# A change to a kernel

A Trainium2 kernel in Tile. Each change is traced through the code before it is run; then its result is given, and at the end why.

## The inputs

The reference program's inputs, by name, type and shape:

~~~text
x: float32 [3125, 256]
src: int32 [53125]
dst: int32 [53125]
edge_attr_8: float32 [53125, 8]
L0_gnn_Wq: float32 [256, 256]
L0_gnn_Wk: float32 [256, 256]
L0_gnn_Wv: float32 [256, 256]
L0_gnn_Wo: float32 [256, 256]
L0_ffn_sW1: float32 [256, 256]
L0_ffn_sb1: float32 [256]
L0_ffn_sW2: float32 [256, 128]
L0_ffn_sb2: float32 [128]
L0_ffn_sW3: float32 [128, 256]
L0_ffn_sb3: float32 [256]
L0_ffn_eW1: float32 [4, 256, 128]
L0_ffn_eb1: float32 [4, 128]
L0_ffn_eW2: float32 [4, 128, 64]
L0_ffn_eb2: float32 [4, 64]
L0_ffn_eW3: float32 [4, 64, 256]
L0_ffn_eb3: float32 [4, 256]
L0_ffn_gW: float32 [256, 4]
L0_ffn_gb: float32 [4]
L1_gnn_W_in: float32 [256, 256]
L1_gnn_b_in: float32 [256]
L1_gnn_W_agg: float32 [3, 256, 256]
L1_gnn_W_self: float32 [3, 256, 256]
L1_gnn_b_hid: float32 [3, 256]
L1_gnn_W_out: float32 [256, 256]
L1_gnn_b_out: float32 [256]
L1_ffn_Wr: float32 [256, 8]
L1_ffn_br: float32 [8]
L1_ffn_ln_g: float32 [8, 256]
L1_ffn_ln_b: float32 [8, 256]
L1_ffn_W1: float32 [8, 256, 1024]
L1_ffn_b1: float32 [8, 1024]
L1_ffn_W2: float32 [8, 1024, 256]
L1_ffn_b2: float32 [8, 256]
L2_gnn_W: float32 [256, 256]
L2_gnn_b: float32 [256]
L2_ffn_Wr: float32 [256, 8]
L2_ffn_br: float32 [8]
L2_ffn_W1: float32 [8, 256, 256]
L2_ffn_b1: float32 [8, 256]
L2_ffn_g1: float32 [8, 256]
L2_ffn_be1: float32 [8, 256]
L2_ffn_m1: float32 [8, 256]
L2_ffn_v1: float32 [8, 256]
L2_ffn_W2: float32 [8, 256, 256]
L2_ffn_b2: float32 [8, 256]
L2_ffn_g2: float32 [8, 256]
L2_ffn_be2: float32 [8, 256]
L2_ffn_m2: float32 [8, 256]
L2_ffn_v2: float32 [8, 256]
L2_ffn_Wo: float32 [8, 256, 256]
L2_ffn_bo: float32 [8, 256]
L3_gnn_W_self: float32 [256, 256]
L3_gnn_W_neigh: float32 [256, 256]
L3_gnn_b: float32 [256]
L3_ffn_W_fx: float32 [256, 512]
L3_ffn_b_fx: float32 [512]
L3_ffn_W_x: float32 [256, 512]
L3_ffn_b_x: float32 [512]
L3_ffn_W_slice: float32 [64, 64]
L3_ffn_b_slice: float32 [64]
L3_ffn_W_q: float32 [64, 64]
L3_ffn_W_k: float32 [64, 64]
L3_ffn_W_v: float32 [64, 64]
L3_ffn_W_out: float32 [512, 256]
L3_ffn_b_out: float32 [256]
L3_ffn_temperature: float32 [1, 8, 1, 1]
~~~

## The kernel

This version passes the check below. Parts that the changes do not touch are left out, as marked.

~~~python
import math
from contextlib import ExitStack, contextmanager
import concourse.bass as bass
import concourse.tile as tile
from concourse import mybir
from concourse.bass import ds
# ... lines 7 to 12 stand in the diff
ALU = mybir.AluOpType
AX = mybir.AxisListType
DVE = mybir.EngineType.DVE
PSUM = bass.MemoryType.PSUM
DRAM = bass.MemoryType.DRAM
N, D = 3125, 256
P, T = 125, 25
E = 53125
J = E // P
# ... lines 22 to 26 left out
H, HD = 8, 32
BIG = 1.0e30
EPS = 1.0e-5
GROUPS = [(0, 4), (4, 4), (8, 4), (12, 4), (16, 3), (19, 3), (22, 3)]
SLOT = 4480
GN = 5
GT = P // GN
G = T * GT
# ... lines 35 to 40 stand in the diff
EB = -(-N // BLK)
DX = D + 4
R_TOKEN, R_TOP, R_SECOND, R_FIRST = D, D + 1, D + 2, D + 3
ROWS = 1280
@with_exitstack
def gnn_ffn_kernel(ctx: ExitStack, tc: tile.TileContext, a, out: bass.AP):
    nc = tc.nc
    data_dep = mybir.DependencyInfo(mybir.DependencyClass.Sync, mybir.DependencyReason.DATA)
    const = ctx.enter_context(tc.tile_pool(name="const", bufs=1))
    wpools = []
    dram = ctx.enter_context(tc.tile_pool(name="dram", bufs=1, space=DRAM))
    ident = const.tile([128, 128], F32, name="ident")
    make_identity(nc, ident)
    iota = const.tile([128, CH], F32, name="iota")
    nc.gpsimd.iota(iota, pattern=[[1, CH]], base=0, channel_multiplier=0,
                   allow_small_or_imprecise_dtypes=True)
    ones = const.tile([128, 128], F32, name="ones")
    nc.vector.memset(ones, 1.0)
    ones_h = const.tile([3, 128], BF16, name="ones_h")
    nc.vector.memset(ones_h, 1.0)
    ident_h = const.tile([128, 128], BF16, name="ident_h")
    nc.vector.tensor_copy(ident_h, ident)
    pcol = const.tile([128, 1], F32, name="pcol")
    nc.gpsimd.iota(pcol, pattern=[[0, 1]], base=0, channel_multiplier=1,
                   allow_small_or_imprecise_dtypes=True)
# ... lines 66 to 71 stand in the diff
    @contextmanager
    def weights(name):
        with tc.tile_pool(name="w" + name, bufs=2) as p:
            wpools.append(p)
            yield
            wpools.pop()
    def slot():
        return wpools[-1].tile([128, SLOT], F32, name="wslot", tag="wslot")
    def rows(*names):
        t = wpools[-1].tile([1, 16], F32, name="wrows", tag="wrows")
        got, at = [], 0
        for name in names:
# ... lines 84 to 86 left out
            got.append(t[:, at:at + n])
            at += n
        return got
    def bias_rows(*names):
# ... lines 91 to 93 left out
        got, at = [], 0
        for name in names:
            n = a[name].shape[-1]
            nc.scalar.dma_start(v[:, at:at + n], a[name].to_broadcast([3, n]))
            got.append(t[:, at:at + n])
# ... lines 99 to 104 left out
        return got
    def spread(name):
        n = a[name].shape[-1]
        t = wpools[-1].tile([P, 8], F32, name="wspread", tag="wspread")
        nc.scalar.dma_start(t[:, :n], a[name].to_broadcast([P, n]))
        return t[:, :n]
    class Packer:
        def __init__(self):
            self.t, self.at = slot(), 0
        def put(self, ap, rows_, shape):
# ... lines 115 to 120 left out
            elif len(shape) == 3:
# ... lines 122 to 129 left out
    def evacuate(dst, src):
        turn[0] ^= 1
        if turn[0]:
            nc.vector.tensor_copy(dst, src)
        else:
            nc.scalar.copy(dst, src)
    def normalize(pool, dst, src, n, tag):
        st = pool.tile([P, 4, 6], F32, name="st" + tag)
        mv = pool.tile([P, 4, 2], F32, name="mv" + tag)
        rs = pool.tile([P, 4], F32, name="rs" + tag)
        for i in range(n):
            nc.vector.bn_stats(st[:, i, :], src[:, i, :])
            nc.vector.bn_aggr(mv[:, i, :], st[:, i, :])
        nc.vector.tensor_scalar(rs[:, :n], mv[:, :n, 1], EPS, None, ALU.add)
        nc.scalar.activation(rs[:, :n], rs[:, :n], AF.Sqrt)
        nc.vector.reciprocal(rs[:, :n], rs[:, :n])
        for i in range(n):
            nc.vector.tensor_scalar(dst[:, i, :], src[:, i, :], mv[:, i, 0:1], rs[:, i:i + 1],
                                    ALU.subtract, ALU.mult)
    def transposed(psum, dst, src, n):
        for k in range(2):
            ps = psum.tile([128, 512], F32, name="tr")
# ... lines 152 to 158 stand in the diff
            nc.tensor.matmul(ps, ones_h[:, :ps.shape[0]], bias, start=True, stop=False)
        for i, (l, r) in enumerate(terms):
            nc.tensor.matmul(ps, l, r, start=(bias is None and i == 0), stop=(i == last))
    def quotient(q, r, key, qi, off):
        nc.vector.tensor_scalar(qi, key, 1.0 / P, None, ALU.mult)
        nc.vector.tensor_copy(q, qi)
        for op, add in ((ALU.is_lt, ALU.subtract), (ALU.is_ge, ALU.add)):
            nc.vector.scalar_tensor_tensor(r, q, -float(P), key, ALU.mult, ALU.add)
            nc.vector.tensor_scalar(off, r, 0.0 if op == ALU.is_lt else float(P), None, op)
            nc.vector.tensor_tensor(q, q, off, add)
        nc.vector.scalar_tensor_tensor(r, q, -float(P), key, ALU.mult, ALU.add)
    def clear_slots(pool):
# ... lines 171 to 173 left out
        for e in range(8):
            xs_fill.append(nc.scalar.dma_start(
                xs_d[e * EB * BLK:(e + 1) * EB * BLK, :].rearrange("(p r) d -> p (r d)", p=128)
                .rearrange("p (h d) -> p h d", d=DX),
                nothing.unsqueeze(1).to_broadcast([128, EB * BLK // 128, DX])))
        xs_fill.append(nc.scalar.dma_start(
            xs_d[8 * EB * BLK:, :].rearrange("(p r) d -> p r d", p=128),
            nothing.unsqueeze(1).to_broadcast([128, BLK // 128, DX])))
    def fan(ap):
        return ap.rearrange("p i q -> p (i q)")
    mid = ctx.enter_context(tc.tile_pool(name="mid", bufs=1))
# ... lines 185 to 187 left out
    flag = mid.tile([1, 1], I32, name="flag")
    ways = {}
    def chunk_tiles(pool):
# ... lines 191 to 197 left out
        ways["forward"] = (rec_c[:, F_ROW, :], src_c, tile_c)
        ways["backward"] = (back_c[:, 1, :], dst_c, back_tile_c)
    def edge_pass(table, acc, pool, psum, way="forward", weighted=False, counted=False):
# ... lines 201 to 203 left out
        for c0 in range(0, CH, 8):
# ... lines 205 to 207 left out
            for c in range(c0, c0 + 8):
# ... lines 209 to 214 left out
                ps = psum.tile([P, 512], F32, name="agg", bufs=4)
# ... lines 216 to 226 left out
                to = acc[:, ds(at[c - c0], 1), :].rearrange("p a d -> p (a d)")
                nc.vector.tensor_add(to, to, ps[:, :n])
    def scatter(name, table, pos, rec, after=None):
# ... lines 230 to 244 left out
    def rank(pool, psum, dig, nb, pos, before, zeros, tiles=None):
# ... lines 246 to 251 left out
        ps = psum.tile([128, 512], F32, name="tr")
# ... lines 253 to 281 left out
    def attention_sorted(both):
        rec_c, back_c = ways["rec"], ways["back_rec"]
        _, src_c, tile_c = ways["forward"]
# ... lines 285 to 295 left out
        with ExitStack() as es:
            sp = es.enter_context(tc.tile_pool(name="sort", bufs=1))
            psum = es.enter_context(tc.tile_pool(name="ps_sort", bufs=2, space=PSUM))
            before = sp.tile([128, 128], F32, name="before")
# ... lines 300 to 312 left out
            off = sp.tile([P, J], F32, name="off")
# ... lines 314 to 321 left out
            with ExitStack() as e2:
# ... lines 323 to 325 left out
                for t0, n in GROUPS:
                    ln = qp.tile([P, 4, D], F32, name="ln")
                    normalize(qp, ln, x[:, t0:t0 + n, :], n, "a")
                    lt = qp.tile([128, 2, 4, P], F32, name="lt")
                    transposed(psum, lt, ln, n)
                    qkv = qp.tile([P, 3, 4, D], F32, name="qkv")
                    for i in range(n):
# ... lines 333 to 336 left out
                        nc.scalar.activation(qkv[:, 0, i, :], p1[:, 0:D], AF.Copy,
                                             scale=float(HD) ** 0.5)
# ... lines 339 to 342 left out
            with ExitStack() as e2:
                gp = e2.enter_context(tc.tile_pool(name="gath", bufs=8))
                rp = e2.enter_context(tc.tile_pool(name="rank_a", bufs=2))
                pos = rp.tile([P, J], F32, name="pos", bufs=1)
                nc.vector.memset(pos, 0.0)
                steps = rank(rp, psum, row, P, pos, before, zeros)
# ... lines 349 to 383 left out
            with ExitStack() as e2:
                rp = e2.enter_context(tc.tile_pool(name="rank_b", bufs=2))
# ... lines 386 to 431 left out
            ps = psum.tile([128, 512], F32, name="tr")
# ... lines 433 to 446 left out
                p1 = psum.tile([128, 512], F32, name="tr")
# ... lines 448 to 460 left out
                p2 = psum.tile([128, 512], F32, name="tr")
                nc.tensor.transpose(p2[:, :H], came, ident[:H, :H])
                got = fp.tile([128, H], F32, name="got", bufs=2)
# ... lines 464 to 490 left out
        with ExitStack() as es:
            fp = es.enter_context(tc.tile_pool(name="turn", bufs=1))
# ... lines 493 to 504 left out
                    ps = psum.tile([128, 512], F32, name="tr")
# ... lines 506 to 531 left out
                at = ap.tile([128, 2, 4, P], F32, name="at")
                transposed(psum, at, ao, n)
                for i in range(n):
                    po = psum.tile([P, D], F32, name="po")
                    product(po, [(at[:, k, i, :], wo[:, k, :]) for k in range(2)])
                    nc.vector.tensor_add(x[:, t0 + i, :], x[:, t0 + i, :], po)
    def gates(pool, psum, lt, n, wg, bias, ne, top):
        ps = psum.tile([P, 512], F32, name="tr")
# ... lines 540 to 547 left out
        def normed(v):
            nc.vector.tensor_reduce(red, v, AX.X, ALU.add)
            nc.vector.reciprocal(red, red)
            nc.vector.tensor_mul(v, v, over(red))
# ... lines 552 to 581 left out
        ps = psum.tile([128, 512], F32, name="tr")
# ... lines 583 to 616 left out
                ln = pool.tile([P, 4, D], F32, name="ln")
                normalize(pool, ln, x[:, t0:t0 + n, :], n, "a")
                lt = pool.tile([128, 2, 4, P], F32, name="lt")
# ... lines 620 to 624 left out
                    ps = psum.tile([128, 512], F32, name="tr")
# ... lines 626 to 644 left out
                    ps = psum.tile([128, 512], F32, name="tr")
# ... lines 646 to 651 left out
                    po = psum.tile([P, D], F32, name="po")
# ... lines 653 to 655 left out
    def convolutions_by_edge():
# ... lines 657 to 659 left out
        w_self = [wp.put(kk(a["W_self"][l]), 128, (2, D)) for l in range(3)]
# ... lines 661 to 663 left out
        with ExitStack() as es:
            pool = es.enter_context(tc.tile_pool(name="conv", bufs=2))
# ... lines 666 to 673 left out
                ln = pool.tile([P, 4, D], F32, name="ln")
                normalize(pool, ln, x[:, t0:t0 + n, :], n, "a")
                lt = pool.tile([128, 2, 4, P], F32, name="lt")
                transposed(psum, lt, ln, n)
                for i in range(n):
                    po = psum.tile([P, D], F32, name="po")
# ... lines 680 to 682 left out
            for l, bias in enumerate((b0, b1, b2)):
# ... lines 684 to 691 left out
                for t0, n in GROUPS:
                    for i in range(n):
                        nc.scalar.activation(acc[:, t0 + i, :D], acc[:, t0 + i, :D], AF.Copy,
                                             scale=inv[:, t0 + i:t0 + i + 1])
                    at = pool.tile([128, 2, 4, P], F32, name="at")
                    transposed(psum, at, acc[:, t0:t0 + n, :], n)
                    ht = pool.tile([128, 2, 4, P], F32, name="lt")
                    transposed(psum, ht, h[:, t0:t0 + n, :], n)
                    for i in range(n):
                        po = psum.tile([P, D], F32, name="po")
                        product(po, [(at[:, k, i, :], w_agg[l][:, k, :]) for k in range(2)]
                                + [(ht[:, k, i, :], w_self[l][:, k, :]) for k in range(2)], bias)
# ... lines 704 to 706 left out
                    else:
                        ht = pool.tile([128, 2, 4, P], F32, name="lt")
                        transposed(psum, ht, h[:, t0:t0 + n, :], n)
                        for i in range(n):
                            po = psum.tile([P, D], F32, name="po")
                            product(po, [(ht[:, k, i, :], w_out[:, k, :]) for k in range(2)], b_out)
                            nc.vector.tensor_add(x[:, t0 + i, :], x[:, t0 + i, :], po)
    class Router:
        NE = 8
        def __init__(self, big, pool, psum):
# ... lines 717 to 733 left out
            nc.scalar.dma_start(self.br, a["br1"].to_broadcast([P, ne]))
            self.before = pool.tile([P, P], F32, name="r_before", bufs=1)
            nc.vector.tensor_scalar(self.before, iota[:P, :P], pcol[:P], None, ALU.is_gt)
            self.start = pool.tile([P, ne], F32, name="r_start", bufs=1)
            nc.vector.tensor_scalar(self.start, iota[:P, :ne], float(EB * BLK), None, ALU.mult)
        def each(self, name, n):
# ... lines 740 to 746 stand in the diff
            self.at[t0] = (ln, l2)
        def gated(self, t0, n):
            pool, psum, ne = self.pool, self.psum, self.NE
            ln, l2 = self.at[t0]
            lt = pool.tile([128, 2, 4, P], F32, name="r_lt", bufs=1)
            transposed(psum, lt, ln, n)
            ps = psum.tile([P, 512], F32, name="tr")
            for i in range(n):
                product(ps[:, i * ne:(i + 1) * ne], [(lt[:, k, i, :], self.wr[:, k, :]) for k in range(2)])
            g, first, cmp_ = self.each("g", n), self.each("rank", n), self.each("cmp", n)
            red = pool.tile([P, 4], F32, name="r_red")[:, :n]
            def over(v, m=ne):
                return v.unsqueeze(2).to_broadcast([P, n, m])
            nc.vector.tensor_tensor(g, ps[:, :n * ne].rearrange("p (i e) -> p i e", e=ne),
                                    self.br.unsqueeze(1).to_broadcast([P, n, ne]), ALU.add)
            nc.vector.tensor_reduce(red, g, AX.X, ALU.max)
            nc.vector.tensor_sub(g, g, over(red))
            nc.scalar.activation(g, g, AF.Exp)
            nc.vector.tensor_reduce(red, g, AX.X, ALU.add)
            nc.vector.reciprocal(red, red)
            nc.vector.tensor_mul(g, g, over(red))
            nc.vector.memset(first, 0.0)
            for e in range(ne):
                v = g[:, :, e:e + 1]
                if e:
                    nc.vector.tensor_tensor(cmp_[:, :, :e], v.to_broadcast([P, n, e]), g[:, :, :e],
                                            ALU.is_gt)
                nc.vector.tensor_tensor(cmp_[:, :, e:], v.to_broadcast([P, n, ne - e]), g[:, :, e:],
                                        ALU.is_ge)
                nc.vector.tensor_add(first, first, cmp_)
            sel = self.each("sel", n)
            top, second = self.each("top", n), self.each("second", n)
            nc.vector.tensor_scalar(sel, first, 2.5, None, ALU.is_lt)
            nc.vector.tensor_scalar(top, first, 1.5, None, ALU.is_lt)
            nc.vector.tensor_sub(second, sel, top)
            nc.vector.tensor_mul(g, g, sel)
            nc.vector.tensor_reduce(red, g, AX.X, ALU.add)
            nc.vector.reciprocal(red, red)
            nc.vector.tensor_mul(g, g, over(red))
            run = self.each("run", n)
            for i in range(n):
                nc.vector.tensor_copy(run[:, i, :], self.count)
                nc.vector.tensor_add(self.count, self.count, sel[:, i, :])
            self.at[t0] = (l2, g, sel, run, (top, second))
        def placed(self, t0, n):
            pool, psum, ne = self.pool, self.psum, self.NE
            l2, g, sel, run, masks = self.at[t0]
            ps = psum.tile([P, 512], F32, name="tr")
            to = ps[:, :n * ne].rearrange("p (i e) -> p i e", e=ne)
            nc.tensor.matmul(ps[:, :n * ne], self.before, fan(sel), start=True, stop=False)
            nc.tensor.matmul(ps[:, :n * ne], ones[:P, :P], fan(run), start=False, stop=True)
            gt = turned_gates(pool, psum, g, n, ne)
            slot_, cmp_ = self.each("slot", n), self.each("cmp2", n)
            nc.vector.tensor_tensor(slot_, to, self.start.unsqueeze(1).to_broadcast([P, n, ne]), ALU.add)
            slots = pool.tile([P, 4], F32, name="r_slots")[:, :n]
            for s in range(2):
                nc.vector.tensor_mul(cmp_, slot_, masks[s])
                nc.vector.tensor_reduce(slots, cmp_, AX.X, ALU.add)
                nc.vector.tensor_copy(self.pos[s][:, t0:t0 + n], slots)
                nc.vector.tensor_mul(cmp_, g, masks[s])
                nc.vector.tensor_reduce(l2[:, :n, R_TOP + s], cmp_, AX.X, ALU.add)
            nc.vector.tensor_tensor(cmp_, masks[0], iota[:P, :ne].unsqueeze(1).to_broadcast([P, n, ne]),
                                    ALU.mult)
            nc.vector.tensor_reduce(l2[:, :n, R_FIRST], cmp_, AX.X, ALU.add)
            nc.vector.tensor_copy(l2[:, :n, R_TOKEN], self.token[:, t0:t0 + n])
            for i in range(n):
                for s in range(2):
                    st = nc.gpsimd.indirect_dma_start(
                        out=xs_d, in_=l2[:, i, :], in_offset=None,
                        out_offset=bass.IndirectOffsetOnAxis(ap=self.pos[s][:, t0 + i:t0 + i + 1], axis=0))
                    tc.declare_no_dep(st.ins, group="tokens", reason="each row of its own")
                    tc.add_to_no_dep_group("tokens", st.ins)
                    for f in xs_fill:
                        tc.add_manual_dep(st.ins, f.ins.name, data_dep, reason="after the fill")
                    self.sent.append(st)
            self.at[t0] = gt
        def shifted(self, t0, n):
            gt = self.at[t0]
            for i in range(n):
                po = self.psum.tile([P, D], F32, name="po")
                product(po, [(gt[:, i, :], self.b2)])
                nc.vector.tensor_add(x[:, t0 + i, :], x[:, t0 + i, :], po)
            nc.sync.dma_start(self.rows_of(t0, n), x[:, t0:t0 + n, :])
        def rows_of(self, t0, n):
            return self.x_d[:N, :].rearrange("(t p) d -> p t d", p=P)[:, t0:t0 + n, :]
    def experts1(route=None):
        ne = 8
        ec_d = dram.tile([ne, 128, 13], F32, name="ec_d")
        with ExitStack() as es:
            big = es.enter_context(tc.tile_pool(name="ex1", bufs=1))
# ... lines 837 to 847 left out
            with ExitStack() as e2:
                pool = e2.enter_context(tc.tile_pool(name="ex1g", bufs=2))
                psum = e2.enter_context(tc.tile_pool(name="ps_ex1g", bufs=2, space=PSUM))
                if route is None:
                    route = Router(big, pool, psum)
# ... lines 853 to 855 left out
                ps = psum.tile([128, 512], F32, name="tr")
# ... lines 857 to 882 left out
            behind = big.tile([128, 1], F32, name="behind")
# ... lines 884 to 886 left out
            R = BLK // 128
# ... lines 888 to 897 left out
            def block(e, place):
# ... lines 899 to 908 left out
                to = pool.tile([128, R], I32, name="to", bufs=3)
# ... lines 910 to 919 left out
                    ps = psum.tile([128, 512], F32, name="tr")
# ... lines 921 to 933 left out
                    po = psum.tile([128, D], F32, name="po")
# ... lines 935 to 951 left out
    def convolution2_by_edge():
        wp = Packer()
        w = wp.put(kk(a["W2g"]), 128, (2, D))
        table = dram.tile([N, D], F32, name="g_d")
        with ExitStack() as es:
# ... lines 957 to 959 left out
            bias = pool.tile([P, D], F32, name="bias", bufs=1)
            nc.scalar.dma_start(bias, a["b2g"].to_broadcast([P, D]))
            dis = pool.tile([P, T], F32, name="dis", bufs=1)
# ... lines 963 to 965 left out
            for t0, n in GROUPS:
                ln = pool.tile([P, 4, D], F32, name="ln")
                normalize(pool, ln, x[:, t0:t0 + n, :], n, "a")
                lt = pool.tile([128, 2, 4, P], F32, name="lt")
                transposed(psum, lt, ln, n)
                for i in range(n):
                    po = psum.tile([P, D], F32, name="po")
                    product(po, [(lt[:, k, i, :], w[:, k, :]) for k in range(2)])
                    nc.scalar.activation(acc[:, t0 + i, :], po, AF.Copy,
                                         scale=dis[:, t0 + i:t0 + i + 1])
# ... lines 976 to 983 left out
    def experts2():
# ... lines 985 to 988 left out
        with ExitStack() as es:
            big = es.enter_context(tc.tile_pool(name="ex2", bufs=1))
# ... lines 991 to 994 left out
            scale = big.tile([128, 2, 16], F32, name="scale")
# ... lines 996 to 1007 left out
                ln = pool.tile([P, 4, D], F32, name="ln")
# ... lines 1009 to 1015 left out
                    po = psum.tile([P, D], F32, name="po")
# ... lines 1017 to 1036 left out
                        po = psum.tile([P, D], F32, name="po")
# ... lines 1038 to 1042 left out
        w_self = wp.put(kk(a["W3_self"]), 128, (2, D))
        w_neigh = wp.put(kk(a["W3_neigh"]), 128, (2, D))
        bias, = bias_rows("b3g")
        table = dram.tile([N, D], F32, name="f_d")
# ... lines 1047 to 1052 left out
                ln = pool.tile([P, 4, D], F32, name="ln")
                normalize(pool, ln, x[:, t0:t0 + n, :], n, "a")
                nc.sync.dma_start(table.rearrange("(t p) d -> p t d", p=P)[:, t0:t0 + n, :], ln[:, :n, :])
                lt = pool.tile([128, 2, 4, P], F32, name="lt")
                transposed(psum, lt, ln, n)
                for i in range(n):
                    po = psum.tile([P, D], F32, name="po")
# ... lines 1060 to 1066 left out
                at = pool.tile([128, 2, 4, P], F32, name="at")
                transposed(psum, at, acc[:, t0:t0 + n, :], n)
                for i in range(n):
                    po = psum.tile([P, D], F32, name="po")
# ... lines 1071 to 1119 left out
                ps = psum.tile([128, 512], F32, name="tr")
# ... lines 1121 to 1124 left out
                    ps = psum.tile([128, 512], F32, name="tr")
# ... lines 1126 to 1137 left out
                ps = psum.tile([128, 512], F32, name="tr")
# ... lines 1139 to 1152 left out
                    ln = pool.tile([P, 4, D + 1], F32, name="ln")
                    nc.vector.memset(ln[:, :, D:], 1.0)
                    normalize(pool, ln[:, :, :D], x[:, t0:t0 + n, :], n, "a")
                    lt = pool.tile([128, 2, 4, P], F32, name="lt")
# ... lines 1157 to 1164 left out
                    ps = psum.tile([128, 512], F32, name="tr")
# ... lines 1166 to 1234 left out
                    po = psum.tile([P, D], F32, name="po")
                    product(po, [(swt[:, q, t, :], mix[:, q, :]) for q in range(4)], b_out3)
                    nc.vector.tensor_add(x[:, t, :], x[:, t, :], po)
    at_d = dram.tile([P, T, T * P], BF16, name="at_d")
    an_d = dram.tile([P, T, T * P], BF16, name="an_d")
    rows_d = dram.tile([3, N], F32, name="rows_d")
    INV_SRC, INV_DST, DIS = range(3)
    def attention():
# ... lines 1243 to 1247 left out
        with ExitStack() as es:
# ... lines 1249 to 1282 left out
            ps = psum.tile([128, 512], F32, name="tr")
# ... lines 1284 to 1309 left out
                ps = psum.tile([128, 512], F32, name="tr")
# ... lines 1311 to 1334 left out
                ln = pool.tile([P, 4, D], F32, name="ln")
                normalize(pool, ln, x[:, t0:t0 + n, :], n, "a")
                lt = pool.tile([128, 2, 4, P], F32, name="lt")
# ... lines 1338 to 1435 left out
            def normed(s):
                nc.vector.tensor_copy(deg[:, s.t:s.t + 1], s.acc[:, H:H + 1])
                inv = pool.tile([P, H], F32, name="inv")
                nc.vector.tensor_scalar(inv, s.acc[:, 0:H], 1.0e-30, None, ALU.max)
                nc.vector.reciprocal(inv, inv)
                s.ao = pool.tile([P, D], F32, name="ao")
                nc.vector.tensor_mul(s.ao.rearrange("p (h d) -> p h d", h=H),
                                     s.acc[:, H + 1:D + H + 1].rearrange("p (h d) -> p h d", h=H),
                                     inv.unsqueeze(2).to_broadcast([P, H, HD]))
# ... lines 1445 to 1448 left out
                s.at = pool.tile([128, 2, P], F32, name="at")
# ... lines 1450 to 1482 left out
            some = big.tile([P, T], F32, name="some")
# ... lines 1484 to 1491 left out
        ps = psum.tile([128, 512], F32, name="bk")
# ... lines 1493 to 1496 left out
    def blocks(pool, psum):
# ... lines 1498 to 1507 left out
        ps = psum.tile([128, 512], F32, name="bk")
        for i, l in enumerate((upto, ones[:P, :GT], within)):
            nc.tensor.matmul(ps[:GT, i * 128:i * 128 + T], l, deg, start=True, stop=True)
        got = pool.tile([GT, 3, T], F32, name="got", bufs=1)
# ... lines 1512 to 1525 left out
        dis = pool.tile([P, T], F32, name="dis_b", bufs=1)
# ... lines 1527 to 1531 left out
        at = pool.tile([P, G // P], I32, name="win_at", bufs=1)
        nc.sync.dma_start(at, ptr_d.rearrange("(b q) -> q b", q=P))
        ends = []
        for k, name in enumerate(("src", "dst")):
            table = a[name]
# ... lines 1537 to 1554 left out
        off = pool.tile([128, G], F32, name="b_off", bufs=1)
# ... lines 1556 to 1574 left out
        def hot(name, v, t, n):
            o = pool.tile([128, GT, n], BF16, name=name)
            nc.vector.tensor_tensor(o, iota_h[:, :n].unsqueeze(1).to_broadcast([128, GT, n]),
                                    v[:, t * GT:(t + 1) * GT].unsqueeze(2).to_broadcast([128, GT, n]),
                                    ALU.is_equal)
            return o
        for t in range(T):
            hr, hc, hs = hot("hr", row_h, t, P), hot("hc", col_h, t, P), hot("hs", til_h, t, T)
            ab = pool.tile([P, T, GT, GN], BF16, name="ab")
            for g0 in range(0, GT, 4):
# ... lines 1585 to 1591 left out
                evacuate(ab[:, :, g0:g0 + n, :],
                         ps[:P, :n * P].rearrange("p (g s d) -> p s g d", g=n, d=GN))
            nc.sync.dma_start(at_d[:, t, :], ab.rearrange("p s g d -> p (s g d)"))
            an = pool.tile([P, T * P], BF16, name="an")
            for s0 in range(0, T, 8):
                n = min(8, T - s0)
                ps = psum.tile([128, 1024], BF16, name="bk")
                for s in range(s0, s0 + n):
                    nc.tensor.transpose(ps[:P, (s - s0) * 128:(s - s0) * 128 + P],
                                        ab[:, s].rearrange("p g d -> p (g d)"), ident_h[:P, :P])
                evacuate(an[:, s0 * P:(s0 + n) * P].rearrange("p (s r) -> p s r", s=n),
                         ps.rearrange("p (s r) -> p s r", s=8)[:P, :n, :P])
            nc.sync.dma_start(an_d[:, t, :], an)
# ... lines 1605 to 1610 left out
        nc.vector.tensor_reduce(fl, flags, AX.X, ALU.add)
        ps = psum.tile([128, 512], F32, name="bk")
        nc.tensor.matmul(ps[:1, 0:1], ones[:P, 0:1], fl, start=True, stop=True)
        fl1 = pool.tile([1, 1], F32, name="fl1", bufs=1)
        nc.vector.tensor_scalar(fl1, ps[:1, 0:1], 0.5, None, ALU.is_gt)
        nc.vector.tensor_copy(flag, fl1)
    def split_parts(pool, hp, v, n, bufs=None):
        r1 = pool.tile([P, 4, D], F32, name="r1", bufs=bufs)
        nc.scalar.copy(hp[:, :, 0, :], v)
# ... lines 1620 to 1665 stand in the diff
    def convolutions(big):
        wp = Packer()
        w_in = wp.put(kk(a["W_in"]), 128, (2, D))
        w_agg = [wp.put(kk(a["W_agg"][l]), 128, (2, D)) for l in range(3)]
        w_self = [wp.put(kk(a["W_self"][l]), 128, (2, D)) for l in range(3)]
        w_out = wp.put(kk(a["W_out"]), 128, (2, D))
        b_in, b0, b1, b2, b_out = bias_rows("b_in", "b_hid0", "b_hid1", "b_hid2", "b_out")
        with ExitStack() as es:
# ... lines 1674 to 1743 stand in the diff
            route.shifted(*behind[-2])
            route.shifted(*behind[-1])
            return route
    def convolution2():
        wp = Packer()
        w = wp.put(kk(a["W2g"]), 128, (2, D))
# ... lines 1750 to 1769 stand in the diff
                    po = psum.tile([P, D], F32, name="po")
                    product(po, [(at[:, k, i * P:(i + 1) * P], w[:, k, :]) for k in range(2)])
                    y = pool.tile([P, D], F32, name="y")
# ... lines 1773 to 1779 stand in the diff
        w_neigh = wp.put(kk(a["W3_neigh"]), 128, (2, D))
        bias, = bias_rows("b3g")
# ... lines 1782 to 1805 stand in the diff
        nc.sync.dma_start(out.rearrange("(t p) d -> p t d", p=P), x)
    load_x()
    attention()
    with weights("main"):
        with tc.tile_pool(name="blocks", bufs=2) as bp, \
                tc.tile_pool(name="ps_blocks", bufs=2, space=PSUM) as bps:
            steps = blocks(bp, bps)
            experts0(steps)
            for _ in steps:
                pass
        with tc.tile_pool(name="routed", bufs=1) as rp:
# ... lines 1817 to 1820 left out
    raised = nc.values_load(flag[0:1, 0:1], min_val=0, max_val=1,
                            skip_runtime_bounds_check_because="a comparison gives 0 or 1")
    with tc.If(raised == 1):
        with tc.tile_pool(name="chunks_g", bufs=1) as cp, weights("general"):
# ... lines 1825 to 1831 left out
def layouts(i):
# ... lines 1833 to 1838 left out
    got = {
        "x": i["x"], "src": i["src"], "dst": i["dst"], "edge_attr_8": i["edge_attr_8"],
# ... lines 1841 to 1877 left out
~~~

## The check

Each version is built for the chip and then run in the instruction-level simulator with its race detector on. The run must end, and the outputs must be finite and agree with the reference within bounds. A version can fail by a data race, a semaphore race, a deadlock, NaN or inf, wrong values, a read of memory that it has not written, or a refusal by the build. The simulator fills memory that was never written with NaN and refuses most reads of bytes that still belong to an earlier tile. Tile gives a tile its slot at its first write; tiles of one tag take their slots in the order in which the code first writes them, while other ready work may be reordered; a deadlock over slots is found when the kernel is built.

## Change 1, to the kernel above

~~~diff
--- before.py
+++ after.py
@@ -7,6 +7,7 @@
 from concourse.masks import make_identity
 from concourse._compat import with_exitstack
 F32 = mybir.dt.float32
+F32R = mybir.dt.float32r
 I32 = mybir.dt.int32
 BF16 = mybir.dt.bfloat16
 AF = mybir.ActivationFunctionType
@@ -35,6 +36,7 @@
 WC, PC = 18, 6
 WE = WC * 128
 MB = 5
+FB = 8
 BLK = 256
 NB = (2 * N + 8 * (BLK - 1)) // BLK
 LEAST = -(-2 * N // (2 * BLK)) * 2
@@ -66,6 +68,8 @@
     later = const.tile([3, 2], F32, name="later")
     for k in range(2):
         nc.vector.tensor_scalar(later[:, k:k + 1], pcol[:3], k + 0.5, -1.0, ALU.is_gt, ALU.mult)
+    ident_r = const.tile([P, P], F32R, name="ident_r")
+    nc.vector.tensor_copy(ident_r, ident[:P, :P])
     x = const.tile([P, T, D], F32, name="x")
     xs_d = dram.tile([(8 * EB + 1) * BLK, DX], F32, name="xs_d")
     xs_fill = []
@@ -152,7 +156,7 @@
             for i in range(n):
                 nc.tensor.transpose(ps[:, i * P:(i + 1) * P], src[:, i, k * 128:(k + 1) * 128],
                                     ident[:P, :P])
-            evacuate(dst[:, k, :n, :].rearrange("f i p -> f (i p)"), ps[:, :n * P])
+            evacuate(dst[:, k, :n, :], ps[:, :n * P].rearrange("f (i p) -> f i p", i=n))
     def product(ps, terms, bias=None):
         last = len(terms) - 1
         if bias is not None:
@@ -740,7 +744,7 @@
             return self.pool.tile([P, 4, self.NE], F32, name="r_" + name)[:, :n, :]
         def normed(self, t0, n):
             pool = self.pool
-            ln = pool.tile([P, 4, D], F32, name="r_ln")
+            ln = pool.tile([P, 4, D], F32, name="r_ln", bufs=1)
             normalize(pool, ln, x[:, t0:t0 + n, :], n, "ra")
             l2 = pool.tile([P, 4, DX], F32, name="r_l2", bufs=4)
             normalize(pool, l2[:, :, :D], ln, n, "rb")
@@ -1620,46 +1624,88 @@
         nc.vector.tensor_sub(r1[:, :n, :], v, hp[:, :, 0, :])
         nc.scalar.copy(hp[:, :, 1, :], r1[:, :n, :])
         nc.vector.tensor_sub(hp[:, :, 2, :], r1[:, :n, :], hp[:, :, 1, :])
-    def block_pass(pool, psum, hp, table, forward, post, own=False):
+    def halves(hp, v):
+        nc.scalar.copy(hp[:, 0], v)
+        nc.vector.tensor_sub(hp[:, 1], v, hp[:, 0].bitcast(F32))
+    def same_parts(pool, psum, hp, v):
+        ps = psum.tile([128, 512], F32, name="tr")
+        for k in range(2):
+            nc.tensor.matmul(ps[:, :4 * P].rearrange("f (i q) -> f i q", i=4),
+                             hp[:, 0, k, :128],
+                             ident_r.unsqueeze(1).to_broadcast([P, 4, P]),
+                             start=(k == 0), stop=(k == 1))
+        turned = psum.tile([128, 512], F32, name="tr")
+        nc.tensor.transpose(turned[:, :P], v[:, 0, :128], ident[:P, :P])
+        want = pool.tile([128, P], F32, name="want", bufs=1)
+        nc.vector.tensor_copy(want, turned[:, :P])
+        off = pool.tile([128, 4, P], F32, name="off", bufs=1)
+        nc.vector.tensor_tensor(off, ps[:, :4 * P].rearrange("f (i q) -> f i q", i=4),
+                                want.unsqueeze(1).to_broadcast([128, 4, P]), ALU.not_equal)
+        some = pool.tile([128, 1], F32, name="some", bufs=1)
+        nc.vector.tensor_reduce(some, off.rearrange("f i q -> f (i q)"), AX.X, ALU.add)
+        ps = psum.tile([128, 512], F32, name="tr")
+        nc.tensor.matmul(ps[:1, 0:1], ones[:, 0:1], some, start=True, stop=True)
+        is_off = pool.tile([1, 1], F32, name="is_off", bufs=1)
+        was = pool.tile([1, 1], F32, name="was", bufs=1)
+        nc.vector.tensor_scalar(is_off, ps[:1, 0:1], 0.5, None, ALU.is_gt)
+        nc.vector.tensor_copy(was, flag)
+        nc.vector.tensor_tensor(was, was, is_off, ALU.max)
+        nc.vector.tensor_copy(flag, was)
+    def block_pass(pool, psum, hp, v, table, forward, ready, post, own=False):
+        steps = [(g, m) for g in range(len(GROUPS)) for m in range(T)]
+        part, cast = [None], {}
+        def fetch(g, m0):
+            t0, n = GROUPS[g]
+            c = n * P
+            if forward:
+                b = pool.tile([P, 4, MB, P], BF16, name="blk", bufs=3)
+                nc.sync.dma_start(b[:, :n], table[:, t0:t0 + n, m0 * P:(m0 + MB) * P].rearrange(
+                    "p i (m q) -> p i m q", m=MB))
+                return b
+            b = pool.tile([P, MB, 4 * P], BF16, name="blk", bufs=3)
+            nc.sync.dma_start(b[:, :, :c], table[:, m0:m0 + MB, t0 * P:t0 * P + c])
+            return b[:, :, :c].rearrange("p m (i q) -> p i m q", i=n)
+        def bring(i):
+            g, m = steps[i]
+            t0, n = GROUPS[g]
+            if m % MB == 0:
+                part[0] = fetch(g, m)
+            f = pool.tile([P, 4, P], F32R, name="cnt_f", bufs=FB)
+            cast[i] = f[:, :n, :]
+            to = nc.scalar.copy if i % 2 else nc.vector.tensor_copy
+            to(cast[i], part[0][:, :n, m % MB, :])
+            if own and t0 <= m < t0 + n:
+                diag = f[:, m - t0, :]
+                nc.vector.tensor_add(diag, diag.bitcast(F32), ident[:P, :P])
+        for i in range(FB - 3):
+            bring(i)
         waits = None
-        for t0, n in GROUPS:
-            c = n * P
-            parts = []
-            for m0 in range(0, T, MB):
-                if forward:
-                    b = pool.tile([P, 4, MB, P], BF16, name="blk", bufs=4)
-                    nc.sync.dma_start(b[:, :n], table[:, t0:t0 + n, m0 * P:(m0 + MB) * P].rearrange(
-                        "p i (m q) -> p i m q", m=MB))
-                    parts.append(b[:, :n])
-                else:
-                    b = pool.tile([P, MB, 4 * P], BF16, name="blk", bufs=4)
-                    nc.sync.dma_start(b[:, :, :c], table[:, m0:m0 + MB, t0 * P:t0 * P + c])
-                    parts.append(b[:, :, :c].rearrange("p m (i q) -> p i m q", i=n))
-            ps = [psum.tile([128, 512], F32, name=f"agg{f}") for f in range(2)]
-            to = [p[:, :c].rearrange("f (i q) -> f i q", i=n) for p in ps]
-            for m in range(T):
-                for f in range(2):
-                    for k in range(3):
-                        l = hp[:, m, k, f * 128:(f + 1) * 128]
-                        nc.tensor.matmul(to[f], l, parts[m // MB][:, :, m % MB, :],
-                                         start=(m == 0 and k == 0),
-                                         stop=(m == T - 1 and k == 2 and not own))
-            if own:
-                for f in range(2):
-                    for i in range(n):
-                        for k in range(3):
-                            nc.tensor.matmul(to[f][:, i, :], hp[:, t0 + i, k, f * 128:(f + 1) * 128],
-                                             ident_h[:P, :P], start=False,
-                                             stop=(i == n - 1 and k == 2))
-            if waits:
-                post(*waits)
-            waits = (t0, n, ps)
-        post(*waits)
+        for i, (g, m) in enumerate(steps):
+            t0, n = GROUPS[g]
+            if i + FB - 3 < len(steps):
+                bring(i + FB - 3)
+            if m == 0:
+                ps = [psum.tile([128, 512], F32, name=f"agg{f}") for f in range(2)]
+            if g == 0:
+                ready(m)
+                halves(hp[:, m], v[:, m, :])
+            f32 = fan(cast.pop(i)) if n == 4 else cast.pop(i)
+            for f in range(2):
+                to = ps[f][:, :n * P] if n == 4 else ps[f][:, :n * P].rearrange("f (i q) -> f i q", i=n)
+                for k in range(2):
+                    nc.tensor.matmul(to, hp[:, m, k, f * 128:(f + 1) * 128],
+                                     f32, start=(m == 0 and k == 0),
+                                     stop=(m == T - 1 and k == 1))
+            if m == T - 1:
+                if waits:
+                    post(*waits)
+                waits = (t0, n, ps)
+        return lambda: post(*waits)
     def scaled(pool, k, t0, n, agg):
         c = n * P
-        r = pool.tile([128, 4 * P], F32, name="scale_row")
+        r = pool.tile([128, 4 * P], F32, name="scale_row", bufs=1)
         nc.scalar.dma_start(r[:, :c], rows_d[k:k + 1, t0 * P:t0 * P + c].to_broadcast([128, c]))
-        at = pool.tile([128, 2, 4 * P], F32, name="at")
+        at = pool.tile([128, 2, 4 * P], F32, name="at", bufs=1)
         for f in range(2):
             nc.vector.tensor_mul(at[:, f, :c], agg[f][:, :c], r[:, :c])
         return at
@@ -1674,70 +1720,68 @@
             hpool = es.enter_context(tc.tile_pool(name="conv_h", bufs=1))
             psum = es.enter_context(tc.tile_pool(name="ps_conv", bufs=2, space=PSUM))
             clear_slots(hpool)
-            new = hpool.tile([P, T, 3, D], BF16, name="hp")
+            hp = hpool.tile([128, T, 2, D], F32R, name="hp")
+            cpool = es.enter_context(tc.tile_pool(name="conv", bufs=2))
+            other = ExitStack()
+            v = other.enter_context(tc.tile_pool(name="conv_v", bufs=1)).tile([P, T, D], F32, name="v")
             with ExitStack() as e2:
                 pool = e2.enter_context(tc.tile_pool(name="conv_in", bufs=2))
-                for t0, n in GROUPS:
-                    ln = pool.tile([P, 4, D], F32, name="ln")
+                for g, (t0, n) in enumerate(GROUPS):
+                    own = (pool, cpool)[g % 2]
+                    ln = own.tile([P, 4, D], F32, name="h", bufs=1)
                     normalize(pool, ln, x[:, t0:t0 + n, :], n, "a")
-                    lt = pool.tile([128, 2, 4, P], F32, name="lt")
+                    lt = own.tile([128, 2, 4, P], F32, name="lt", bufs=1)
                     transposed(psum, lt, ln, n)
-                    h = pool.tile([P, 4, D], F32, name="h")
                     for i in range(n):
                         po = psum.tile([P, D], F32, name="po")
                         product(po, [(lt[:, k, i, :], w_in[:, k, :]) for k in range(2)], b_in)
-                        evacuate(h[:, i, :], po)
-                    split_parts(pool, new[:, t0:t0 + n], h[:, :n, :], n)
-            pool = es.enter_context(tc.tile_pool(name="conv", bufs=2))
-            other = ExitStack()
-            opool = other.enter_context(tc.tile_pool(name="conv_o", bufs=1))
-            route, behind = None, []
+                        evacuate(v[:, t0 + i, :], po)
+            pool, route, behind, late = cpool, [], [], []
+            def ready(m):
+                if m == GROUPS[-1][0] and late:
+                    late.pop()()
             for l, bias in enumerate((b0, b1, b2)):
-                old = new
-                if l == 0:
-                    new = opool.tile([P, T, 3, D], BF16, name="hp")
-                elif l == 1:
-                    new = hpool.tile([P, T, 3, D], BF16, name="hp")
-                else:
-                    other.close()
-                    rpool = es.enter_context(tc.tile_pool(name="route", bufs=2))
-                    route = Router(big, rpool, psum)
-                def post(t0, n, agg):
+                def post(t0, n, agg, l=l, bias=bias):
+                    if l == 2 and not route:
+                        other.close()
+                        rpool = es.enter_context(tc.tile_pool(name="route", bufs=2))
+                        route.append(Router(big, rpool, psum))
                     if l == 2:
                         if len(behind) > 1:
-                            route.placed(*behind[-2])
+                            route[0].placed(*behind[-2])
                         if behind:
-                            route.gated(*behind[-1])
+                            route[0].gated(*behind[-1])
                     at = scaled(pool, INV_SRC, t0, n, agg)
-                    ht = pool.tile([128, 2, 4, P], F32, name="lt")
+                    ht = pool.tile([128, 2, 4, P], F32, name="lt", bufs=1)
                     for f in range(2):
                         ps = psum.tile([128, 512], F32, name="tr")
                         for i in range(n):
-                            for k in range(3):
+                            for k in range(2):
                                 nc.tensor.matmul(ps[:, i * P:(i + 1) * P],
-                                                 old[:, t0 + i, k, f * 128:(f + 1) * 128],
-                                                 ident_h[:P, :P], start=(k == 0), stop=(k == 2))
+                                                 hp[:, t0 + i, k, f * 128:(f + 1) * 128],
+                                                 ident_r, start=(k == 0), stop=(k == 1))
                         evacuate(fan(ht[:, f, :n, :]), ps[:, :n * P])
-                    h = pool.tile([P, 4, D], F32, name="h")
+                    h = v[:, t0:t0 + n, :] if l < 2 else pool.tile([P, 4, D], F32, name="h", bufs=1)
                     for i in range(n):
                         po = psum.tile([P, D], F32, name="po")
                         product(po, [(at[:, k, i * P:(i + 1) * P], w_agg[l][:, k, :]) for k in range(2)]
                                 + [(ht[:, k, i, :], w_self[l][:, k, :]) for k in range(2)], bias)
                         nc.scalar.activation(h[:, i, :], po, AF.Relu)
                     if l < 2:
-                        split_parts(pool, new[:, t0:t0 + n], h[:, :n, :], n, bufs=1)
                         return
-                    ht = pool.tile([128, 2, 4, P], F32, name="lt")
+                    ht = pool.tile([128, 2, 4, P], F32, name="lt", bufs=1)
                     transposed(psum, ht, h, n)
                     for i in range(n):
                         po = psum.tile([P, D], F32, name="po")
                         product(po, [(ht[:, k, i, :], w_out[:, k, :]) for k in range(2)], b_out)
                         nc.vector.tensor_add(x[:, t0 + i, :], x[:, t0 + i, :], po)
                     if len(behind) > 1:
-                        route.shifted(*behind[-2])
-                    route.normed(t0, n)
+                        route[0].shifted(*behind[-2])
+                    route[0].normed(t0, n)
                     behind.append((t0, n))
-                block_pass(pool, psum, old, an_d, False, post)
+                late.append(block_pass(pool, psum, hp, v, an_d, False, ready, post))
+            late.pop()()
+            route = route[0]
             route.placed(*behind[-2])
             route.gated(*behind[-1])
             route.placed(*behind[-1])
@@ -1750,20 +1794,20 @@
         with ExitStack() as es:
             pool = es.enter_context(tc.tile_pool(name="gcn", bufs=2))
             psum = es.enter_context(tc.tile_pool(name="ps_gcn", bufs=2, space=PSUM))
-            hp = pool.tile([P, T, 3, D], BF16, name="hp", bufs=1)
+            hp = pool.tile([P, T, 2, D], F32R, name="hp", bufs=1)
+            v = pool.tile([P, T, D], F32, name="v", bufs=1)
             bias = pool.tile([P, D], F32, name="bias", bufs=1)
             nc.scalar.dma_start(bias, a["b2g"].to_broadcast([P, D]))
             dis = pool.tile([P, T], F32, name="dis", bufs=1)
             nc.vector.tensor_scalar(dis, deg, 1.0, None, ALU.add)
             nc.scalar.activation(dis, dis, AF.Sqrt)
             nc.vector.reciprocal(dis, dis)
-            for t0, n in GROUPS:
-                ln = pool.tile([P, 4, D], F32, name="ln")
-                normalize(pool, ln, x[:, t0:t0 + n, :], n, "a")
-                for i in range(n):
-                    nc.scalar.activation(ln[:, i, :], ln[:, i, :], AF.Copy,
-                                         scale=dis[:, t0 + i:t0 + i + 1])
-                split_parts(pool, hp[:, t0:t0 + n], ln[:, :n, :], n)
+            def ready(m):
+                for t0, n in GROUPS:
+                    if m == t0:
+                        normalize(pool, v[:, t0:t0 + n, :], x[:, t0:t0 + n, :], n, "a")
+                        for t in range(t0, t0 + n):
+                            nc.scalar.activation(v[:, t, :], v[:, t, :], AF.Copy, scale=dis[:, t:t + 1])
             def post(t0, n, agg):
                 at = scaled(pool, DIS, t0, n, agg)
                 for i in range(n):
@@ -1773,7 +1817,7 @@
                     nc.vector.tensor_add(y, po, bias)
                     nc.scalar.activation(y, y, AF.Tanh)
                     nc.vector.tensor_add(x[:, t0 + i, :], x[:, t0 + i, :], y)
-            block_pass(pool, psum, hp, at_d, True, post, own=True)
+            block_pass(pool, psum, hp, v, at_d, True, ready, post, own=True)()
     def convolution3():
         wp = Packer()
         w_self = wp.put(kk(a["W3_self"]), 128, (2, D))
@@ -1782,24 +1826,23 @@
         with ExitStack() as es:
             pool = es.enter_context(tc.tile_pool(name="sage", bufs=2))
             psum = es.enter_context(tc.tile_pool(name="ps_sage", bufs=2, space=PSUM))
-            hp = pool.tile([P, T, 3, D], BF16, name="hp", bufs=1)
-            for t0, n in GROUPS:
-                ln = pool.tile([P, 4, D], F32, name="ln")
-                normalize(pool, ln, x[:, t0:t0 + n, :], n, "a")
-                split_parts(pool, hp[:, t0:t0 + n], ln[:, :n, :], n)
+            hp = pool.tile([P, T, 2, D], F32R, name="hp", bufs=1)
+            v = pool.tile([P, T, D], F32, name="v", bufs=1)
+            def ready(m):
+                for t0, n in GROUPS:
+                    if m == t0:
+                        normalize(pool, v[:, t0:t0 + n, :], x[:, t0:t0 + n, :], n, "a")
+            def post(t0, n, agg):
+                at = scaled(pool, INV_DST, t0, n, agg)
                 lt = pool.tile([128, 2, 4, P], F32, name="lt")
-                transposed(psum, lt, ln, n)
+                transposed(psum, lt, v[:, t0:t0 + n, :], n)
                 for i in range(n):
                     po = psum.tile([P, D], F32, name="po")
-                    product(po, [(lt[:, k, i, :], w_self[:, k, :]) for k in range(2)], bias)
+                    product(po, [(at[:, k, i * P:(i + 1) * P], w_neigh[:, k, :]) for k in range(2)]
+                            + [(lt[:, k, i, :], w_self[:, k, :]) for k in range(2)], bias)
                     nc.vector.tensor_add(x[:, t0 + i, :], x[:, t0 + i, :], po)
-            def post(t0, n, agg):
-                at = scaled(pool, INV_DST, t0, n, agg)
-                for i in range(n):
-                    po = psum.tile([P, D], F32, name="po")
-                    product(po, [(at[:, k, i * P:(i + 1) * P], w_neigh[:, k, :]) for k in range(2)])
-                    nc.vector.tensor_add(x[:, t0 + i, :], x[:, t0 + i, :], po)
-            block_pass(pool, psum, hp, at_d, True, post)
+            block_pass(pool, psum, hp, v, at_d, True, ready, post)()
+            same_parts(pool, psum, hp, v)
     def load_x():
         nc.sync.dma_start(x, a["x"].rearrange("(t p) d -> p t d", p=P))
     def store_x():
~~~

### Trace

1. Hunks, in order.
 - `F32R` and `FB = 8` are added.
 - `ident_r` is [125, 125] F32R in `const`, written by VectorE.
 - `transposed` evacuates through a 3-D view.
 - `r_ln` drops to one buffer.
 - `halves` and `same_parts` are new. `block_pass` is rewritten around `hp`, `v`, `ready`, a `cnt_f` ring of 8 and `blk` with 3 slots.
 - `scaled` uses single buffers.
 - `convolutions` holds one `hp` [128, T, 2, D] F32R and a `v` [P, T, D].
 - `convolution2` and `convolution3` hold `hp` [P, T, 2, D] and `v` [P, T, D]. `convolution3` moves the self product into `post` and ends with `same_parts`.

2. `ident_r`: written once by `nc.vector.tensor_copy(ident_r, ident[:P, :P])`, both sides [125, 125], after `make_identity`. Its later readers use that name, so the first read finds written bytes.

3. `transposed`: with n = 3 the source is `ps[:, :375]` split i = 3 and the destination is `dst[:, k, :3, :]`. Both are [128, 3, 125]. Like the flattened form, this one permits a destination whose group dimension is larger. The line is consistent.

4. `bring` and the `cnt_f` ring: the prologue brings steps 0 to 4. Trip i = 0 brings 5 and pops 0. A middle trip, i = 80 (g = 3, m = 5), brings 85 (m = 10, a new `fetch`). The last, i = 174, brings nothing, since 179 is not below 175. At most 6 casts are live against 8 slots. Does `part[0]` get replaced too early? Each cast of a block is coded before the next fetch, and there are three `blk` slots, so a fetch only waits for casts already coded. No cycle appears.

5. Shapes in `fetch`: forward gives `b`, [P, 4, MB, P], indexed `[:, :n, m % MB, :]`, which is [125, n, 125]. Backward returns the view "p m (i q) -> p i m q" with i = n, and the same index gives [125, n, 125]. `cast[i] = f[:, :n, :]` matches. For `own`, m = 17 in group (16, 3) writes `f[:, 1, :]` after the copy, inside n. The right operand therefore always has 125 partitions.

6. PSUM: `agg0` and `agg1` with two buffers take four banks, `tr` two, `po` two: eight in total. Does a third group need `agg` before the first is read? Group 2 takes its tiles at m = 0, after `post` of group 0 at m = 24 of group 1. Across passes, the last `post` of pass l runs in `ready(22)` of pass l + 1, group 0, ahead of group 1's tiles. Slots suffice.

7. Overwriting `hp` across passes: in pass l + 1, `halves` rewrites tile m at g == 0. The pending `post` of group (22, 3) reads `hp[:, 22..24]` and is called by `ready(22)` before `halves` of 22. Tiles 0 to 21 are already rewritten but their own posts have run. With `l=l, bias=bias` bound by default, the late post keeps its own layer. `v` of tiles 22 to 24 is written there before it is split.

8. Lifetime of `v` in `convolutions`: `other.close()` happens in the first l = 2 `post`, which is coded at i = 49 (g = 1, m = 24), after all 25 tiles were split at g == 0. `h` at l = 2 comes from `pool`. Nothing reads `v` afterwards. The `late.pop()` of layer 1 ran at m = 22 of that pass, before the close. The order holds.

9. Operand shapes of `halves` in `convolutions`. The tile is `hp = hpool.tile([128, T, 2, D], F32R, name="hp")` and the source is `.tile([P, T, D], F32, name="v")`, P = 125. The call `halves(hp[:, m], v[:, m, :])` at i = 0, m = 0 passes [128, 2, 256] and [125, 256]. Then `nc.scalar.copy(hp[:, 0], v)` has output [128, 256] and input [125, 256]: 32768 elements against 32000. Is there any slice down to P? None: `halves` indexes only dimension 1, and the call slices only the tile index. The SBUF page says an instruction carries a single `num_active_channels` count, so this copy cannot write 128 partitions from 125. `nc.vector.tensor_sub(hp[:, 1], v, hp[:, 0].bitcast(F32))` mixes 125 and 128 among its inputs the same way.

10. Could that be a deliberate padding of the contraction to 128? Then the other operand would need 128 rows. In `block_pass`, `lhsT` is `hp[:, m, k, f * 128:(f + 1) * 128]`, [128, 128], while `f32` comes from `cnt_f` [P, 4, P], 125 partitions. `lhsT.T @ rhs` contracts 128 against 125. In `post`, `hp[:, t0 + i, k, ...]` against `ident_r` [125, 125] repeats it. No printed line fills rows 125 to 127 of `hp`, nor any padding in `cnt_f`, `ident_r` or `v`. So padding is not carried through; the mismatch stands on every use.

11. The sibling passes: `convolution2` and `convolution3` declare `hp` as `[P, T, 2, D]`, so `halves` there is [125, 256] on both sides and the matmuls contract 125 with 125. Their `ready` normalises `v` of a group at m = t0 before `halves` of that tile. `convolution3`'s `post` transposes `v` that is never rewritten.

12. `same_parts`: `hp[:, 0, k, :128]` is [125, 128], the broadcast `ident_r` is [125, 4, 125], and the output is [128, 4, 125], 500 columns in one bank. `want` is [128, 125]. `off`, `some` and `ones[:, 0:1]` all have 128 partitions. `flag` is read after its earlier write in `blocks`. How many bits float32r keeps is something the Trainium skill does not say, but a difference only raises `flag`, which leads to the left-out general branch.

13. Space: two 38400-byte `hp` tiles become 51200 plus 25600, again 76800; `cnt_f` adds 16000, while `blk` loses a slot of 5000 and several tags lose a buffer. The total cannot be formed from the printed lines.

14. Weighing: the buffer rotations and the deferred `post` look sound. The partition disagreement of step 9 occurs while tracing the first `halves` of `convolutions`, independent of any schedule and before any simulation; if the copy were somehow accepted, the matmul with 128 against 125 contraction rows follows at once. A builder lenient on both would instead leave rows 125 to 127 unwritten and read, a weaker possibility. The forecast is a refusal by the build on mismatched operand shapes.

Verdict before the run: the build refuses it (chance of passing: 6 in 100).

### Result

The version was refused by the build.

~~~text
AssertionError: tensor_copy partition size mismatch: AP[0] has 128 partitions, AP[1] has 125 partitions
  line 1860, in gnn_ffn_kernel: experts1(convolutions(rp))
  line 1782, in convolutions: late.append(block_pass(pool, psum, hp, v, an_d, False, ready, post))
  line 1691, in block_pass: halves(hp[:, m], v[:, m, :])
  line 1628, in halves: nc.scalar.copy(hp[:, 0], v)
~~~

## Trying a fix

Step 9 found this: the message's 128 partitions are those of `hp[:, 0]` from `hpool.tile([128, T, 2, D], F32R, name="hp")`, its 125 those of `v`. The repair must give `hp` P partitions at its declaration, which also makes every matmul contract 125 with 125.

~~~diff
--- before.py
+++ after.py
@@ -1721,5 +1721,5 @@
             psum = es.enter_context(tc.tile_pool(name="ps_conv", bufs=2, space=PSUM))
             clear_slots(hpool)
-            hp = hpool.tile([128, T, 2, D], F32R, name="hp")
+            hp = hpool.tile([P, T, 2, D], F32R, name="hp")
             cpool = es.enter_context(tc.tile_pool(name="conv", bufs=2))
             other = ExitStack()
~~~

With `hp` of P partitions, the copy and subtraction in `halves` see 125 on every side, and both matmul uses meet 125 rows. Bytes per partition stay 51200, so the patch adds no space. The refusal came at the first `halves`, so the space total, the float32r matmuls with 125 or 375 columns and `same_parts` are still untested. Their rotations traced cleanly, which makes a pass more likely than not. Chance of passing: 72 in 100.

The patched version was refused by the build.

~~~text
DOES NOT COMPILE: (Matmult: I-12087)Source Kernel "kernel:"File "kernel.py",line 1760 [INTERNAL_ERROR] [NCC_IXCG864] ISA check failed
 6# 0x0000559805C7E59B in bin/walrus_driver
[cut]
~~~

### A second try, on top of the first

The first fault is gone; another that it hid shows. The cut message says `ISA check failed` for a Matmult at line 1760. Counting from the traceback's line 1782, `late.append(...)`, that is the change's `nc.tensor.matmul(ps[:, i * P:(i + 1) * P],` in `post`, with `hp` against `ident_r`, both F32R. Unlike `block_pass` with n = 4, which streams 500 columns from column 0, it streams 125 and may start at column 125, an odd offset. The message names no clause; likely float32r wants even counts and starts. The repair supplies 126 columns at starts 0, 128, 256, 384. The same slip stands in `block_pass` with n = 3 (375 columns) and in `same_parts` (rows of 125), mended with 376 and 126.

~~~diff
--- before.py
+++ after.py
@@ -69,6 +69,6 @@
     for k in range(2):
         nc.vector.tensor_scalar(later[:, k:k + 1], pcol[:3], k + 0.5, -1.0, ALU.is_gt, ALU.mult)
-    ident_r = const.tile([P, P], F32R, name="ident_r")
-    nc.vector.tensor_copy(ident_r, ident[:P, :P])
+    ident_r = const.tile([P, P + 1], F32R, name="ident_r")
+    nc.vector.tensor_copy(ident_r, ident[:P, :P + 1])
     x = const.tile([P, T, D], F32, name="x")
     xs_d = dram.tile([(8 * EB + 1) * BLK, DX], F32, name="xs_d")
@@ -1631,7 +1631,7 @@
         ps = psum.tile([128, 512], F32, name="tr")
         for k in range(2):
-            nc.tensor.matmul(ps[:, :4 * P].rearrange("f (i q) -> f i q", i=4),
+            nc.tensor.matmul(ps[:, :4 * (P + 1)].rearrange("f (i q) -> f i q", i=4),
                              hp[:, 0, k, :128],
-                             ident_r.unsqueeze(1).to_broadcast([P, 4, P]),
+                             ident_r.unsqueeze(1).to_broadcast([P, 4, P + 1]),
                              start=(k == 0), stop=(k == 1))
         turned = psum.tile([128, 512], F32, name="tr")
@@ -1640,5 +1640,5 @@
         nc.vector.tensor_copy(want, turned[:, :P])
         off = pool.tile([128, 4, P], F32, name="off", bufs=1)
-        nc.vector.tensor_tensor(off, ps[:, :4 * P].rearrange("f (i q) -> f i q", i=4),
+        nc.vector.tensor_tensor(off, ps[:, :4 * (P + 1)].rearrange("f (i q) -> f i q", i=4)[:, :, :P],
                                 want.unsqueeze(1).to_broadcast([128, 4, P]), ALU.not_equal)
         some = pool.tile([128, 1], F32, name="some", bufs=1)
@@ -1672,7 +1672,9 @@
                 part[0] = fetch(g, m)
             f = pool.tile([P, 4, P], F32R, name="cnt_f", bufs=FB)
-            cast[i] = f[:, :n, :]
+            cast[i] = fan(f)[:, :n * P + n % 2]
+            if n % 2:
+                nc.vector.tensor_copy(f[:, n, 0:1], ident[:P, 127:128])
             to = nc.scalar.copy if i % 2 else nc.vector.tensor_copy
-            to(cast[i], part[0][:, :n, m % MB, :])
+            to(f[:, :n, :], part[0][:, :n, m % MB, :])
             if own and t0 <= m < t0 + n:
                 diag = f[:, m - t0, :]
@@ -1690,7 +1692,7 @@
                 ready(m)
                 halves(hp[:, m], v[:, m, :])
-            f32 = fan(cast.pop(i)) if n == 4 else cast.pop(i)
+            f32 = cast.pop(i)
             for f in range(2):
-                to = ps[f][:, :n * P] if n == 4 else ps[f][:, :n * P].rearrange("f (i q) -> f i q", i=n)
+                to = ps[f][:, :n * P + n % 2]
                 for k in range(2):
                     nc.tensor.matmul(to, hp[:, m, k, f * 128:(f + 1) * 128],
@@ -1758,8 +1760,9 @@
                         for i in range(n):
                             for k in range(2):
-                                nc.tensor.matmul(ps[:, i * P:(i + 1) * P],
+                                nc.tensor.matmul(ps[:, i * 128:i * 128 + P + 1],
                                                  hp[:, t0 + i, k, f * 128:(f + 1) * 128],
                                                  ident_r, start=(k == 0), stop=(k == 1))
-                        evacuate(fan(ht[:, f, :n, :]), ps[:, :n * P])
+                        evacuate(ht[:, f, :n, :],
+                                 ps.rearrange("f (i q) -> f i q", i=4)[:, :n, :P])
                     h = v[:, t0:t0 + n, :] if l < 2 else pool.tile([P, 4, D], F32, name="h", bufs=1)
                     for i in range(n):
~~~

Every F32R matmul now streams 126, 4 by 126, 376 or 500 columns from an even start, within 512 per bank. The extra columns are written, with zeros of `ident`, and never evacuated. The tiles keep their size apart from one column in `ident_r`. The clause was inferred, since the message is cut, and the values and races have never been simulated. These risks remain, yet a pass is somewhat more likely than not. Chance of passing: 70 in 100.

The patched version passed the check.

The run confirms that the two tries together suffice for the check; it was not run on a chip. The patch cures both faults, at the price of a few extra zero columns and of the 3-D form for n = 3. Which clause line 1760 broke stays open: count, start and stride changed together, and the hunks for 375 columns and `same_parts` were not tested alone, so "The same slip stands" there is an inference that no message bears out. "every matmul contract 125 with 125" holds for those reading `hp`, not for every matmul; those of `product` in `post` contract 128, or 3 for the bias.

## Why change 1 failed

The first rule comes from the builder's assertion: the two operands of a copy must cover the same number of partitions. In the passing kernel the tiles named `hp` in `convolutions` were `[P, T, 3, D]`, in step with what was split into them.

The second rule comes from the ISA check at code generation: a float32r matmul must have a form that this check accepts. The runs bear out that 125 columns at starts `i * P` in `post` were not in such a form, and that 126 columns at starts `i * 128` are. An even count, an even start, or both is likely what it asks, and the runs do not separate them. Before the change, these lines multiplied BF16 parts of `hp` by `ident_h[:P, :P]`, and the block matmuls were BF16 too, so no float32r rule applied to them.

On a chip. The build refuses this version, so no program exists and nothing reaches a chip.

The trace in hindsight. The forecast of a refusal was right, and by the true cause of the first message. Step 9 decided it: it found no slice between `hp` and `v`. Step 10 tested the reading of the extra rows as padding and rejected it. The recounts agree: 32768 against 32000 elements, 6 live casts against 8 slots, eight banks, and, in `convolutions`, 76800 bytes for the two `hp` tiles before and for `hp` with `v` after.

The trace did not foresee the second refusal. It compared shapes but did not ask whether a float32r matmul may stream 125 columns from column 125; step 12 counted the 500 columns against one bank and raised the bits that float32r keeps, but did not raise the form of the matmul. Whether the builder would also refuse the 128-against-125 contraction of step 10 is not run. Step 13 formed no total, since lines are left out; the patched version passed, so its tiles fit, and its outputs stayed within the check's bounds.

To carry over. When a tile is redeclared with a new shape or dtype, compare its partition count with each operand that must share it (the input and output of a copy, all tensors of an elementwise instruction, the two inputs of a matmul), and look for a slice on dimension 0 along the call chain; sibling declarations of the same name, here `[P, T, 2, D]` elsewhere, show the odd one. When the dtype of a matmul changes as well, look again at the column count and start of each of its uses, since a form that was legal for the old dtype may not be legal for the new one.
